# A change to a kernel

A Trainium2 kernel in raw Bass. Each change is traced through the code before it is run; then its result is given, and at the end why.

## The inputs

From the reference program:

~~~python
kernel_name = 'mk_decoder_postln_d2_seqx_r4_061b62'
~~~

The reference program's inputs, by name, type and shape:

~~~text
x: float32 [8, 256, 256]
ctx_1024: float32 [8, 256, 256]
L0_attn_norm1_w: float32 [256]
L0_attn_norm1_b: float32 [256]
L0_attn_wq: float32 [256, 256]
L0_attn_bq: float32 [256]
L0_attn_wk: float32 [256, 256]
L0_attn_bk: float32 [256]
L0_attn_wv: float32 [256, 256]
L0_attn_bv: float32 [256]
L0_attn_wg: float32 [256, 256]
L0_attn_bg: float32 [256]
L0_attn_wo: float32 [256, 256]
L0_attn_bo: float32 [256]
L0_attn_gn_w: float32 [256]
L0_attn_gn_b: float32 [256]
L0_attn_norm2_w: float32 [256]
L0_attn_norm2_b: float32 [256]
L0_attn_w_in: float32 [256, 1364]
L0_attn_b_in: float32 [1364]
L0_attn_w_out: float32 [682, 256]
L0_attn_b_out: float32 [256]
L0_xattn_w_q: float32 [256, 256]
L0_xattn_b_q: float32 [256]
L0_xattn_w_k: float32 [256, 256]
L0_xattn_b_k: float32 [256]
L0_xattn_w_v: float32 [256, 256]
L0_xattn_b_v: float32 [256]
L0_xattn_w_o: float32 [256, 256]
L0_xattn_b_o: float32 [256]
L0_ffn_W_r: float32 [256, 256]
L0_ffn_W_k: float32 [256, 256]
L0_ffn_W_v: float32 [256, 256]
L0_ffn_mu_r: float32 [256]
L0_ffn_mu_k: float32 [256]
L1_attn_W_qkv: float32 [256, 768]
L1_attn_b_qkv: float32 [768]
L1_attn_W_out: float32 [256, 256]
L1_attn_b_out: float32 [256]
L1_attn_rel_emb_k: float32 [129, 16]
L1_attn_rel_emb_v: float32 [129, 16]
L1_xattn_igate_w: float32 [4, 768]
L1_xattn_igate_b: float32 [4]
L1_xattn_fgate_w: float32 [4, 768]
L1_xattn_fgate_b: float32 [4]
L1_xattn_out_w: float32 [256]
L1_ffn_w_q: float32 [256, 2048]
L1_ffn_bn_gamma: float32 [2048]
L1_ffn_bn_beta: float32 [2048]
L1_ffn_keys: float32 [8, 64, 2, 128]
L1_ffn_down_embed: float32 [4096, 256]
L1_ffn_up_embed: float32 [4096, 256]
~~~

## The kernel

This version passes the check below. Parts that the changes do not touch are left out, as marked.

~~~python
from contextlib import ExitStack
import concourse.bass as bass
from concourse import mybir
import numpy as np
P = 128
BATCHES = 8
SEQ = 256
D = 256
DC = D // P
TT = SEQ // P
HEADS = 16
HD = D // HEADS
GROUPS = 4
# ... lines 14 to 55 left out
def tiles(b):
    return b[:].rearrange("p (t d) -> p t d", t=2)
# ... lines 58 to 87 left out
def retention_layer(nc, mem, bank, ident_in, x_in, x_out, w, nb):
    def sb(name, shape, dt=F32):
        return mem.enter_context(nc.sbuf_tensor("ret_" + name, [P] + shape, dt))
# ... lines 91 to 106 left out
    VW = 32
    qT, kT = sb("qT", [2, 2, DC, SEQ]), sb("kT", [2, DC, SEQ])
    v, gate = sb("v", [2, TT, HEADS, VW]), sb("gate", [2, TT, D])
    rU = sb("rU", [2, GROUPS, SEQ])
    NS = 8
    SCORE_BANKS = (1, 2, 5, 6)
    probs = sb("probs", [NS, 512])
# ... lines 114 to 140 left out
    with nc.Block() as block:
# ... lines 142 to 198 left out
        def _(act):
            act.wait_ge(loaded, 16 * len(loads))
            act.wait_ge(consts, 1)
            with act.Fori(0, nb // 2) as i:
# ... lines 203 to 217 left out
                for u in range(2):
                    for h in range(HEADS):
                        act.wait_ge(probs_ready, (2 * i + u) * HEADS + h + 1)
                        nc.scalar.activation(probs[:, h % NS, P:256], bank[SCORE_BANKS[h % 4]][:, P:256],
                                             ACT.Copy).then_inc(far_ready, 1)
# ... lines 223 to 228 left out
                for u in range(2):
                    act.wait_ge(gT_mm, 2 * i + u + 1)
                    nc.scalar.activation(gT[:, u], tiles(bank[4 * u + 1]), ACT.Copy).then_inc(gT_ready, 1)
# ... lines 232 to 242 left out
        def _(dve):
            dve.wait_ge(loaded, 16 * len(loads))
            with dve.Fori(0, nb // 2) as i:
# ... lines 246 to 267 left out
                for u in range(2):
                    for h in range(HEADS):
                        m = (2 * i + u) * HEADS + h + 1
                        dve.wait_ge(s_mm, m)
                        dve.tensor_tensor(own_keys(probs[:, h % NS]), own_keys(bank[SCORE_BANKS[h % 4]][:]),
# ... lines 273 to 279 left out
                for u in range(2):
                    dve.wait_ge(rU_turned, 2 * i + u + 1)
                    r = [bank[4 * u + 1 + t][:].rearrange("p (h e) -> p h e", e=VW)[:, :, 0:HD] for t in range(TT)]
# ... lines 283 to 337 left out
        def _(pe):
            pe.wait_ge(loaded, 16 * len(loads))
            pe.wait_ge(consts, 1)
            with pe.Fori(0, nb // 2) as i:
# ... lines 342 to 354 left out
                for u in range(2):
# ... lines 356 to 371 left out
                    def values(g):
                        if g == 0:
                            pe.wait_ge(v_faded, n + 1)
                        pe.wait_ge(far_ready, n * HEADS + 4 * g + 4)
                        for t in range(TT):
                            for k in range(4):
                                h, j = 4 * g + k, 32 * k
                                r = tiles(bank[4 * u + 3 * (g // 2)])[j:j + VW, g % 2, :]
                                last = pe.matmul(r[:, t * P:256], v[:, u, t, h, :],
                                                 probs[:, h % NS, 256 * t:256 * t + 256 - P * t],
                                                 start=t == 0, stop=t == TT - 1)
                        return last
                    scores(0)
                    for g in range(GROUPS):
                        if g + 1 < GROUPS:
                            scores(g + 1)
                        last = values(g)
                    last.then_inc(ret_mm, 1)
                for u in range(2):
                    pe.wait_ge(rU_ready, 2 * i + u + 1)
                    for t in range(TT):
                        for g in range(GROUPS):
# ... lines 394 to 423 left out
def cross_attention_layer(nc, mem, bank, ident_in, x_in, x_out, w, nb):
    def sb(name, shape, dt=F32):
        return mem.enter_context(nc.sbuf_tensor("xat_" + name, [P] + shape, dt))
# ... lines 427 to 429 left out
    VW = 32
    XS = 6
    RING = 6
    UNITS = GROUPS * nb
# ... lines 434 to 443 left out
    v = sb("v", [3, TT, HEADS, VW])
    mx, nmxT = sb("mx", [2, TT, HEADS]), sb("nmxT", [2, SEQ])
    probs = sb("probs", [2, 4, TT, SEQ])
    oU, rsum = sb("oU", [2, GROUPS, SEQ]), sb("rsum", [TT, HEADS])
# ... lines 448 to 457 left out
    sk_mm, probs_ready, values_mm, oU_ready, oU_turned = (sem("sk_mm"), sem("probs_ready"), sem("values_mm"),
                                                          sem("oU_ready"), sem("oU_turned"))
# ... lines 460 to 466 left out
    STEPS = range(-4, UNITS + 10)
    def unit(k):
        return k if 0 <= k < UNITS else None
    def batch(k):
        return k // GROUPS if k % GROUPS == 0 and 0 <= k // GROUPS < nb else None
    def first_of(s):
        return unit(s)
    def second_of(s):
        return unit(s - 5)
    def values_of(s):
        return unit(s - 6)
    def x_turn_of(s):
        return batch(s + 4)
    def kv_of(s):
        return batch(s + 3)
    def q_of(s):
        return batch(s + 1)
    def mx_turn_of(s):
        return batch(s - 4)
    def oU_turn_of(s):
        return batch(s - 10)
    def o_turn_of(s):
        return batch(s - 11)
    def out_of(s):
        return batch(s - 12)
    def head(U, r):
        return (U // GROUPS,) + place(4 * (U % GROUPS) + r)
# ... lines 494 to 498 left out
    with nc.Block() as block:
        @block.sync
        def _(sp):
# ... lines 502 to 507 left out
            for s in STEPS:
# ... lines 509 to 514 left out
                if (b := mx_turn_of(s)) is not None:
                    sp.wait_ge(nmxT_ready, b + 1)
                    for g in range(GROUPS):
# ... lines 518 to 526 left out
        def _(pool):
# ... lines 528 to 537 left out
            for s in STEPS:
# ... lines 539 to 546 left out
        def _(act):
# ... lines 548 to 555 left out
            for s in STEPS:
                if (b := mx_turn_of(s)) is not None:
                    act.wait_ge(mx_turned, b + 1)
                    if b >= 2:
                        act.wait_ge(nmx_placed[b % 2], GROUPS * 16 * (b // 2))
                    nc.scalar.activation(nmxT[0:HEADS, b % 2, :], work[0:HEADS, 0:SEQ], ACT.Copy, scale=-1.0)\
                        .then_inc(nmxT_ready, 1)
                if (b := x_turn_of(s)) is not None:
# ... lines 564 to 566 left out
                    nc.scalar.activation(xT[:, b % 2], tiles(work), ACT.Copy).then_inc(xT_ready, 1)
# ... lines 568 to 577 left out
                if (U := values_of(s)) is not None:
                    b = U // GROUPS
                    act.wait_ge(values_mm, U + 1)
                    if b >= 2 and U % GROUPS == 0:
                        act.wait_ge(oU_turned, TT * (b - 1))
                    nc.scalar.activation(oU[:, b % 2, U % GROUPS], tiles(sums)[:, U % 2], ACT.Copy)\
                        .then_inc(oU_ready, 1)
                if (U := second_of(s)) is not None:
                    for r in range(4):
                        act.wait_ge(sk_mm, 4 * U + r + 1)
                        if r == 0 and U >= 2:
                            act.wait_ge(values_mm, U - 1)
                        nc.scalar.activation(probs[:, U % 2, r], tiles(second_bank(U, r)), ACT.Exp)\
                            .then_inc(probs_ready, 1)
                if (b := o_turn_of(s)) is not None:
# ... lines 593 to 595 left out
                    nc.scalar.activation(oT[:, b % 2], tiles(work), ACT.Copy).then_inc(oT_ready, 1)
        @block.vector
        def _(dve):
            dve.wait_ge(loaded, 16 * len(loads))
            dve.wait_ge(consts, 1)
            def part_of_o(b, t):
                dve.wait_ge(oU_turned, TT * b + t + 1)
                parts = work[:].rearrange("p (h e) -> p h e", e=VW)
# ... lines 604 to 607 left out
            for s in STEPS:
                if (U := first_of(s)) is not None:
                    b = U // GROUPS
                    for r in range(4):
                        dve.wait_ge(sq_mm, 4 * U + r + 1)
                        if b >= 2 and U % GROUPS == 0 and r == 0:
                            dve.wait_ge(mx_turned, b - 1)
                        dve.tensor_reduce(mx[:, b % 2, :, 4 * (U % GROUPS) + r], tiles(first_bank(U, r)), AX.X,
                                          ALU.max).then_inc(max_taken, 1)
                if (b := kv_of(s)) is not None:
                    dve.wait_ge(v_mm, b + 1)
                    if b >= 3:
                        dve.wait_ge(values_mm, GROUPS * (b - 2))
# ... lines 621 to 642 left out
        def _(pe):
            pe.wait_ge(loaded, 16 * len(loads))
            pe.wait_ge(consts, 1)
            def first(U):
                b = U // GROUPS
# ... lines 648 to 661 left out
            def second(U):
                b = U // GROUPS
                pe.wait_ge(nmx_placed[b % 2], GROUPS * 16 * (b // 2 + 1))
                for t in range(TT):
                    for r in range(4):
# ... lines 667 to 669 left out
                        if t == 0 and r >= 2:
                            pe.wait_ge(max_taken, min(4 * (U + 5) + r - 1, 4 * UNITS))
# ... lines 672 to 676 left out
            def values(U):
                b, g = U // GROUPS, U % GROUPS
                pe.wait_ge(v_ready, b + 1)
                pe.wait_ge(probs_ready, 4 * U + 4)
                if U >= 1:
                    pe.wait_ge(oU_ready, U)
                for c in range(TT):
                    for r in range(4):
                        last = pe.matmul(tiles(sums)[VW * r:VW * r + VW, U % 2], v[:, b % 3, c, 4 * g + r, :],
                                         probs[:, U % 2, r, c, :], start=c == 0, stop=c == TT - 1)
                last.then_inc(values_mm, 1)
# ... lines 688 to 722 left out
            def turn_oU(b, t, m):
                if t == 0:
                    pe.wait_ge(oU_ready, GROUPS * (b + 1))
# ... lines 726 to 730 left out
                for g in range(GROUPS):
                    last = pe.transpose(work[:, g * P:g * P + P], oU[:, b % 2, g, t * P:t * P + P], ident[:])
                last.then_inc(oU_turned, 1)
# ... lines 734 to 742 left out
            for s in STEPS:
                m = s // GROUPS
# ... lines 745 to 754 left out
                if (U := values_of(s)) is not None:
                    values(U)
# ... lines 757 to 768 left out
def channel_mix_layer(nc, mem, bank, ident_in, x_in, x_out, w, nb):
    def sb(name, shape, dt=F32):
        return mem.enter_context(nc.sbuf_tensor("mix_" + name, [P] + shape, dt))
# ... lines 772 to 778 left out
    before, mixed = sb("before", [2, 2, DC, SEQ]), sb("mixed", [2, 2, DC, SEQ])
# ... lines 780 to 790 left out
    with nc.Block() as block:
# ... lines 792 to 807 left out
        def _(act):
            act.wait_ge(loaded, 16 * len(loads))
            act.wait_ge(consts, 1)
            with act.Fori(0, nb // 2) as i:
                for u in range(2):
                    act.wait_ge(turned, 2 * i + u + 1)
                    nc.scalar.activation(shifted[:, u, :, 1:SEQ + 1], tiles(bank[4 * u]), ACT.Copy)\
                        .then_inc(xT_ready, 1)
                for u in range(2):
                    act.wait_ge(xT_ready, 2 * i + u + 1)
                    for k in range(2):
                        for c in range(DC):
                            last = nc.scalar.activation(before[:, u, k, c, :], shifted[:, u, c, 0:SEQ], ACT.Copy,
# ... lines 821 to 865 left out
                    for g in range(DC):
                        last = project(pe, tiles(bank[4 * u + 2])[:, g], wk[:, :, g * P:g * P + P], mixed[:, u, 1])
                    last.then_inc(k_mm, 1)
                    by_token(pe, tiles(bank[4 * u + 1]), mixed[:, u, 0], wr).then_inc(r_mm, 1)
                for u in range(2):
                    pe.wait_ge(k_act_ready, 2 * i + u + 1)
                    by_token(pe, tiles(bank[4 * u + 3]), k_act[:, u], wv).then_inc(v_mm, 1)
def relative_attention_layer(nc, mem, bank, ident_in, x_in, x_out, w, nb):
    def sb(name, shape, dt=F32):
        return mem.enter_context(nc.sbuf_tensor("rel_" + name, [P] + shape, dt))
    def sem(name):
        return nc.alloc_semaphore("rel_" + name)
    SCALE = HD ** -0.5
    REACH = 64
    BAND = P + REACH - 1
    NEAR = P + REACH
    ROW = 512
    WIDE = 640
    VW = 32
    UNITS = GROUPS * nb
    PW = 2 * ROW
    ident = sb("ident", [P])
    wq, wk, wv, wo = (sb(n, [DC, D]) for n in ("wq", "wk", "wv", "wo"))
    cols, bo = sb("cols", [8]), sb("bo", [D])
    bq, bk, bv, far_v = cols[:, 0:2], cols[:, 2:4], cols[:, 4:6], cols[:, 6:8]
    own, minus_own, bq_own = sb("own", [2]), sb("minus_own", [2]), sb("bq_own", [2, DC])
    reach_k, band_k = sb("reach_k", [2 * P - 1]), sb("band_k", [TT, BAND])
    near_v, base_v, band_v = sb("near_v", [TT, HD]), sb("base_v", [TT, HD]), sb("band_v", [TT, VW])
    const_in, const_row = sb("const_in", [TT, DC, P]), sb("const_row", [TT, D])
    XS = 6
    xin, xT = sb("xin", [XS, TT, D]), sb("xT", [2, DC, SEQ])
    qT, kT, v = sb("qT", [2, 2, DC, SEQ]), sb("kT", [2, DC, SEQ]), sb("v", [3, TT, HEADS, VW])
# ... lines 898 to 904 stand in the diff
    half = sb("half", [2])
    st, mv, ve, rs = sb("st", [2, TT, 6]), sb("mv", [2, TT, 2]), sb("ve", [2, 2]), sb("rs", [2, 2])
    qr_rows = [nc.dram_tensor(f"rel_qr_rows{k}", (P, 2, PW), F32, kind="Internal").ap() for k in range(2)]
    p_rows = [nc.dram_tensor(f"rel_p_rows{k}", (P, 2, PW), F32, kind="Internal").ap() for k in range(2)]
    loaded, consts, const_mm, const_ready = sem("loaded"), sem("consts"), sem("const_mm"), sem("const_ready")
    x_loaded, stored = [sem(f"x_loaded{k}") for k in range(XS)], [sem(f"stored{k}") for k in range(2)]
    turned, xT_ready, q_mm, k_mm, v_mm = sem("turned"), sem("xT_ready"), sem("q_mm"), sem("k_mm"), sem("v_mm")
    q_ready, k_ready, v_ready, xbo_ready = sem("q_ready"), sem("k_ready"), sem("v_ready"), sem("xbo_ready")
    qr_mm, qr_act, qr_dve = sem("qr_mm"), sem("qr_act"), sem("qr_dve")
    qr_saved, bias_loaded = [sem(f"qr_saved{k}") for k in range(2)], [sem(f"bias_loaded{k}") for k in range(2)]
    s_mm, summed_ready, probs_ready = sem("s_mm"), sem("summed_ready"), sem("probs_ready")
    p_saved, dist_loaded = [sem(f"p_saved{k}") for k in range(2)], [sem(f"dist_loaded{k}") for k in range(3)]
    far_ready, pT_mm, pT_act, pT_dve = sem("far_ready"), sem("pT_mm"), sem("pT_act"), sem("pT_dve")
    wT_mm, wT_dve, wT_act, values_mm, oU_ready = (sem("wT_mm"), sem("wT_dve"), sem("wT_act"), sem("values_mm"),
                                                  sem("oU_ready"))
    oU_turned, o_ready, o_turned, oT_ready, o_mm = (sem("oU_turned"), sem("o_ready"), sem("o_turned"),
                                                    sem("oT_ready"), sem("o_mm"))
    x_used, var, rstd, y_ready = sem("x_used"), sem("var"), sem("rstd"), sem("y_ready")
    zero = w["ext_v"].shape[0] // 2
    loads = [(ident[:], ident_in), (cols[:], w["cols"]), (bo[:], w["bo"].partition_broadcast(P)),
             (own[:], w["own"]), (wq[:], w["wq"]), (wk[:], w["wk"]), (wv[:], w["wv"]), (wo[:], w["wo"])]
    loads += [(reach_k[a * HD:a * HD + HD], w["ext_kT"][:, zero - P + 1:zero + P]) for a in range(P // HD)]
    loads += [(near_v[0:P - 1, 0], w["ext_v"][zero - REACH + 1:zero + REACH]),
              (near_v[P - 1:P, 0], w["ext_v"][zero - REACH:zero - REACH + 1]),
              (near_v[0:1, 1], w["ext_v"][zero + REACH:zero + REACH + 1]),
# ... lines 930 to 936 stand in the diff
        return k // GROUPS if k % GROUPS == 0 and 0 <= k // GROUPS < nb else None
    def scores_of(s):
        return unit(s + 1)
    def table_of(s):
# ... lines 941 to 958 stand in the diff
        row = qr[:, U % 2, r // 2, :, r % 2]
        return bass.AP(row.tensor, row.offset, [list(row.ap[0]), [2 * (BAND + P), TT], [2, BAND]])
    with nc.Block() as block:
        @block.sync
        def _(sp):
            for b in range(2):
                sp.dma_start(xin[:, b], batch_of(x_in, b)).then_inc(x_loaded[b], 16)
            load_all(sp, loaded, loads)
            for b in range(2, XS):
                sp.dma_start(xin[:, b], batch_of(x_in, b)).then_inc(x_loaded[b], 16)
            for s in STEPS:
                if (U := turn_of(s)) is not None:
                    sp.wait_ge(p_saved[U % 2], 16 * (U // 2 + 1))
                    if U >= 3:
                        sp.wait_ge(wT_mm, 2 * (U - 2))
                    for t, first in ((0, 2 * NEAR), (1, 0)):
                        skewed = bass.AP(p_rows[U % 2].tensor, first, [[2 * PW + 2, P], [PW, 2], [1, 2 * NEAR]])
                        sp.dma_start(by_dist[:, U % 3, t, :, 0:NEAR].rearrange("p h k e -> p h (k e)"), skewed)\
                            .then_inc(dist_loaded[U % 3], 16)
                if (U := unit(s + 2)) is not None:
                    sp.wait_ge(qr_saved[U % 2], 16 * (U // 2 + 1))
                    if U >= 2:
                        sp.wait_ge(summed_ready, 4 * (U - 1))
                    for t, first in ((0, 2 * (P - 1)), (1, 2 * (2 * P + REACH - 2))):
                        skewed = bass.AP(qr_rows[U % 2].tensor, first, [[2 * PW - 2, P], [PW, 2], [1, 2 * NEAR]])
                        sp.dma_start(bias[:, U % 2, t, :, REACH * t:REACH * t + NEAR]
                                     .rearrange("p h k e -> p h (k e)"), skewed).then_inc(bias_loaded[U % 2], 16)
                if (b := out_of(s - 1)) is not None:
                    sp.wait_ge(y_ready, b + 1)
                    sp.dma_start(batch_of(x_out, b), yout[:, b % 2]).then_inc(stored[b % 2], 16)
                    if b + XS < nb:
                        sp.wait_ge(x_used, b + 1)
                        sp.dma_start(xin[:, b % XS], batch_of(x_in, b + XS)).then_inc(x_loaded[b % XS], 16)
                if (U := scores_of(s)) is not None:
# ... lines 993 to 995 left out
                    sp.dma_start(p_rows[U % 2], probs[:, U % 2, :, REACH:REACH + ROW]
# ... lines 997 to 1007 left out
        def _(pool):
            pool.memset(half[:], -0.5)
            pool.memset(qr[:], 0.0)
            pool.memset(probs[:], 0.0)
            pool.memset(bias[:], 0.0)
            pool.memset(v[:], 1.0)
            pool.memset(band_v[:], 0.0)
            pool.wait_ge(loaded, 16 * len(loads))
            pool.tensor_scalar(minus_own[:], own[:], -SCALE, None, ALU.mult)
            pool.drain()
            pool.tensor_tensor(bq_own[:], bq.unsqueeze(1).broadcast_to([P, 2, DC]), over(minus_own[:], DC), ALU.mult)
            for t, far in ((0, 2 * P - 2), (1, 0)):
                pool.tensor_scalar(band_k[:, t], reach_k[:, REACH * t:REACH * t + BAND], reach_k[:, far:far + 1], None,
                                   ALU.subtract)
            pool.tensor_tensor(band_v[:, :, 0:HD], near_v[:], base_v[:], ALU.subtract)
            pool.drain()
            for t in range(TT):
                last = pool.tensor_scalar(const_in[:, t], over(bv, P), far_v[:, t:t + 1], None, ALU.add)
            last.then_inc(consts, 1)
            pool.wait_ge(const_ready, 1)
            for s in STEPS:
                if (b := x_turn_of(s - 1)) is not None:
                    pool.wait_ge(turned, b + 1)
                    pool.tensor_tensor(xin[:, b % XS], xin[:, b % XS], const_row[:], ALU.add).then_inc(xbo_ready, 1)
                if (b := out_of(s - 1)) is not None:
                    pool.wait_ge(var, b + 1)
                    pool.tensor_tensor(rs[:, b % 2], ve[:, b % 2], half[:], ALU.pow).then_inc(rstd, 1)
        @block.scalar
        def _(act):
            act.wait_ge(loaded, 16 * len(loads))
            act.wait_ge(consts, 1)
            def exponentials(U, r):
                act.wait_ge(summed_ready, 4 * U + r + 1)
                if r == 0 and U >= 2:
                    act.wait_ge(pT_mm, 4 * (U - 1))
                    act.wait_ge(p_saved[U % 2], 16 * (U // 2))
                for t, at in ((0, WIDE - SEQ), (1, 0)):
                    last = nc.scalar.activation(probs[:, U % 2, r // 2, at:at + SEQ, r % 2], summed[:, r, t], ACT.Exp,
                                                bias=low[:, r, t:t + 1], scale=-1.0)
# ... lines 1047 to 1055 stand in the diff
                    act.wait_ge(turned, b + 1)
                    if b >= 2:
                        act.wait_ge(v_mm, b - 1)
                    nc.scalar.activation(xT[:, b % 2], tiles(bank[0]), ACT.Copy).then_inc(xT_ready, 1)
                if (b := project_of(s - 1)) is not None:
                    act.wait_ge(q_mm, b + 1)
                    if b >= 2:
                        act.wait_ge(s_mm, 4 * GROUPS * (b - 1))
                    for par in range(2):
                        for c in range(DC):
                            last = nc.scalar.activation(qT[:, b % 2, par, c, :], tiles(bank[0])[:, c, :], ACT.Identity,
                                                        bias=bq_own[:, par, c:c + 1], scale=minus_own[:, par:par + 1])
                    last.then_inc(q_ready, 1)
                    act.wait_ge(k_mm, b + 1)
                    for c in range(DC):
                        last = nc.scalar.activation(kT[:, b % 2, c, :], tiles(bank[1])[:, c, :], ACT.Identity,
                                                    bias=bk[:, c:c + 1])
                    last.then_inc(k_ready, 1)
                if (b := o_turn_of(s - 1)) is not None:
                    act.wait_ge(o_turned, b + 1)
                    if b >= 2:
                        act.wait_ge(o_mm, b - 1)
                    nc.scalar.activation(oT[:, b % 2], tiles(bank[3]), ACT.Copy).then_inc(oT_ready, 1)
                if (U := turn_of(s)) is not None:
                    keep_turned(U, 0)
                if (U := scores_of(s)) is not None:
                    exponentials(U, 0)
                if (U := turn_of(s)) is not None:
                    keep_turned(U, 2)
# ... lines 1085 to 1095 stand in the diff
                if (U := table_of(s)) is not None:
                    if U >= 2:
                        act.wait_ge(qr_saved[U % 2], 16 * (U // 2))
                    for r in range(2):
# ... lines 1100 to 1112 stand in the diff
            dve.wait_ge(const_mm, 1)
            dve.tensor_tensor(const_row[:], tiles(bank[0]), bo[:].unsqueeze(1).broadcast_to([P, TT, D]), ALU.add)\
                .then_inc(const_ready, 1)
            def add_bias(U, r):
                dve.wait_ge(s_mm, 4 * U + r + 1)
                if r == 0:
                    dve.wait_ge(bias_loaded[U % 2], 32 * (U // 2 + 1))
                if U >= 1:
                    dve.wait_ge(probs_ready, 4 * (U - 1) + r + 1)
                for t in range(TT):
                    last = dve.tensor_tensor_reduce(summed[:, r, t], tiles(bank[r])[:, t],
                                                    bias[:, U % 2, t, r // 2, :, r % 2], 1.0, 3.0e38, ALU.add, ALU.min,
                                                    low[:, r, t:t + 1])
# ... lines 1126 to 1134 stand in the diff
                dve.tensor_reduce(rows[:, 0, :, :, NEAR], rows[:, 0, :, :, 0:REACH + 1], AX.X, ALU.add)
                dve.tensor_reduce(rows[:, 1, :, :, 0], rows[:, 1, :, :, P:NEAR], AX.X, ALU.add).then_inc(far_ready, 1)
            for s in STEPS:
                if (b := project_of(s - 1)) is not None:
                    dve.wait_ge(v_mm, b + 1)
                    if b >= 3:
                        dve.wait_ge(values_mm, GROUPS * (b - 2))
                    dve.tensor_copy(v[:, b % 3, :, :, 0:HD].rearrange("p t h e -> p (t h) e"),
                                    bank[2][:].rearrange("p (a e) -> p a e", e=HD)).then_inc(v_ready, 1)
                if (b := gather_of(s - 1)) is not None:
                    dve.wait_ge(oU_turned, b + 1)
                    if b >= 2:
                        dve.wait_ge(o_turned, b - 1)
                    for t in range(TT):
                        parts = bank[1 + t][:].rearrange("p (h e) -> p h e", e=VW)
                        dve.reciprocal(rsum[:, t], parts[:, :, HD])
                        dve.drain()
                        last = dve.tensor_tensor(o[:, b % 2, t].rearrange("p (h e) -> p h e", e=HD),
                                                 parts[:, :, 0:HD], over(rsum[:, t], HD), ALU.mult)
                    last.then_inc(o_ready, 1)
                if (b := out_of(s - 1)) is not None:
                    dve.wait_ge(o_mm, b + 1)
                    dve.wait_ge(xbo_ready, b + 1)
                    if b >= 2:
                        dve.wait_ge(stored[b % 2], 16 * (b // 2))
                    dve.tensor_tensor(yout[:, b % 2], tiles(bank[0]), xin[:, b % XS], ALU.add).then_inc(x_used, 1)
                    dve.drain()
                    row_stats(dve, yout[:, b % 2], st[:, b % 2], mv[:, b % 2], ve[:, b % 2]).then_inc(var, 1)
                if (U := scores_of(s)) is not None:
                    add_bias(U, 0)
                if (U := turn_of(s)) is not None:
# ... lines 1166 to 1184 stand in the diff
                if (U := table_of(s)) is not None:
                    if U >= 2:
                        dve.wait_ge(qr_saved[U % 2], 16 * (U // 2))
                    for r in range(2, 4):
# ... lines 1189 to 1194 stand in the diff
            pe.wait_ge(consts, 1)
            for t in range(TT):
                for c in range(DC):
                    last = pe.matmul(tiles(bank[0])[:, t], const_in[:, t, c], wo[:, c], start=c == 0, stop=c == DC - 1)
            last.then_inc(const_mm, 1)
            pe.wait_ge(const_ready, 1)
            def scores(U, s):
                b = U // GROUPS
                pe.wait_ge(q_ready, b + 1)
                pe.wait_ge(k_ready, b + 1)
                if (n := x_turn_of(s - 1)) is not None:
                    pe.wait_ge(xT_ready, n + 1)
                if (n := project_of(s - 1)) is not None:
                    pe.wait_ge(q_ready, n + 1)
                    pe.wait_ge(k_ready, n + 1)
                    pe.wait_ge(v_ready, n + 1)
                if (n := gather_of(s - 1)) is not None:
                    pe.wait_ge(o_ready, n + 1)
                if (n := o_turn_of(s - 1)) is not None:
                    pe.wait_ge(oT_ready, n + 1)
                if (n := out_of(s - 1)) is not None:
                    pe.wait_ge(x_used, n + 1)
                last_table = min(U + 1, UNITS - 1)
                for t in range(TT):
                    for r in range(4):
                        _, c, par, at = head(U, r)
                        if t == 0:
                            pe.wait_ge((qr_act, qr_dve)[r // 2], 2 * last_table + r % 2 + 1)
                            if U >= 1:
                                pe.wait_ge(summed_ready, 4 * (U - 1) + r + 1)
                        last = pe.matmul(tiles(bank[r])[:, t], qT[at:at + ROWS, b % 2, par, c, t * P:t * P + P],
                                         kT[at:at + ROWS, b % 2, c, :], start=True, stop=True)
                        if t == TT - 1:
                            last.then_inc(s_mm, 1)
            def table(U, s):
                b = U // GROUPS
# ... lines 1231 to 1243 left out
                                         qT[at:at + ROWS, b % 2, par, c, t * P:t * P + P],
                                         band_k[at:at + ROWS, t], start=True, stop=True)
                        if t == TT - 1:
                            last.then_inc(qr_mm, 1)
            def turn_probs(U, r):
                pe.wait_ge(probs_ready, 4 * U + r + 1)
                if 2 * U + r // 2 >= 1:
                    pe.wait_ge((pT_act, pT_dve)[r % 2], 2 * U + r // 2)
                for c in range(TT):
                    for t, first in ((0, WIDE - SEQ), (1, 0)):
                        at = first + c * P
                        last = pe.transpose(bank[4 + r % 2][:, (2 * c + t) * P:(2 * c + t) * P + P],
                                            probs[:, U % 2, r // 2, at:at + P, r % 2], ident[:])
                last.then_inc(pT_mm, 1)
            def turn_dist(U, k):
                pe.wait_ge(far_ready, U + 1)
                if k == 1:
                    pe.wait_ge(wT_dve, U + 1)
                elif U >= 1:
                    pe.wait_ge(wT_act, U)
                for e in range(2):
                    for t, first in ((0, REACH + 1), (1, 0)):
                        last = pe.transpose(bank[6][:, (2 * e + t) * P:(2 * e + t) * P + P],
                                            by_dist[:, U % 3, t, k, first:first + P, e], ident[:])
                last.then_inc(wT_mm, 1)
            def values(U):
                b, g = U // GROUPS, U % GROUPS
                pe.wait_ge(v_ready, b + 1)
                pe.wait_ge(pT_act, 2 * U + 2)
                pe.wait_ge(pT_dve, 2 * U + 2)
                if U >= 1:
                    pe.wait_ge(oU_ready, U)
# ... lines 1276 to 1282 stand in the diff
                for t in range(TT):
                    for r in range(4):
                        last = pe.matmul(acc[VW * r:VW * r + VW, t * P:t * P + P], band_v[:, t],
                                         wT[:, U % 2, r // 2, r % 2, t * P:t * P + P], start=False, stop=t == TT - 1)
                last.then_inc(values_mm, 1)
            def all_read(s):
                if (n := min(s + 4, UNITS)) >= 1:
                    pe.wait_ge(qr_act, 2 * n)
                    pe.wait_ge(qr_dve, 2 * n)
                if (n := min(s + 2, UNITS)) >= 1:
                    pe.wait_ge(summed_ready, 4 * n)
            for s in STEPS:
                if (U := scores_of(s)) is not None:
                    scores(U, s)
                if (U := turn_of(s)) is not None:
# ... lines 1298 to 1313 stand in the diff
                    turn(pe, tiles(bank[0]), xin[:, b % XS], ident).then_inc(turned, 1)
                if (b := gather_of(s)) is not None:
                    all_read(s)
                    pe.wait_ge(oU_ready, GROUPS * (b + 1))
                    for t in range(TT):
                        for g in range(GROUPS):
                            last = pe.transpose(bank[1 + t][:, g * P:g * P + P], oU[:, b % 2, g, t * P:t * P + P],
                                                ident[:])
                    last.then_inc(oU_turned, 1)
                if (b := project_of(s)) is not None:
                    all_read(s)
                    pe.wait_ge(xT_ready, b + 1)
                    for k, wt, done in ((0, wq, q_mm), (1, wk, k_mm)):
                        for g in range(DC):
                            last = project(pe, tiles(bank[k])[:, g], wt[:, :, g * P:g * P + P], xT[:, b % 2])
                        last.then_inc(done, 1)
                    by_token(pe, tiles(bank[2]), xT[:, b % 2], wv).then_inc(v_mm, 1)
                if (b := o_turn_of(s)) is not None:
                    all_read(s)
                    pe.wait_ge(o_ready, b + 1)
                    turn(pe, tiles(bank[3]), o[:, b % 2], ident).then_inc(o_turned, 1)
                if (b := out_of(s)) is not None:
                    all_read(s)
                    pe.wait_ge(oT_ready, b + 1)
                    by_token(pe, tiles(bank[0]), oT[:, b % 2], wo).then_inc(o_mm, 1)
def mlstm_layer(nc, mem, bank, ident_in, x_in, x_out, w, nb):
    NH, DH = 4, 64
    def sb(name, shape, dt=F32, rows=P):
        return mem.enter_context(nc.sbuf_tensor("mls_" + name, [rows] + shape, dt))
    def sem(name):
        return nc.alloc_semaphore("mls_" + name)
    ident, mask, minus = sb("ident", [P]), sb("mask", [384]), sb("minus", [NH, P], rows=NH)
    w_gate, w_ctx = sb("w_gate", [3, DC, 2, NH]), sb("w_ctx", [DC, 2, NH])
# ... lines 1347 to 1381 left out
    with nc.Block() as block:
# ... lines 1383 to 1414 left out
        def _(act):
            act.wait_ge(loaded, 16 * len(loads))
            act.wait_ge(consts, 1)
            with act.Fori(0, nb // 2) as i:
                for u in range(2):
                    act.wait_ge(turned, 2 * i + u + 1)
                    nc.scalar.activation(xT[:, u], tiles(bank[4 * u]), ACT.Copy).then_inc(xT_ready, 1)
                    act.wait_ge(c_loaded[u], 32 * (i + 1))
                    nc.scalar.activation(v[:, u, :, :, 0:DH], cin[:, u].rearrange("p t (h e) -> p t h e", e=DH),
                                         ACT.Copy).then_inc(v_ready, 1)
# ... lines 1425 to 1599 left out
def peer_layer(nc, mem, bank, ident_in, x_in, x_out, w, nb):
# ... lines 1601 to 1606 left out
    def sb(name, shape, dt=F32, c=mem):
        return c.enter_context(nc.sbuf_tensor("per_" + name, [P] + shape, dt))
# ... lines 1609 to 1615 left out
    with ExitStack() as pre:
# ... lines 1617 to 1635 left out
        with nc.Block() as block:
# ... lines 1637 to 1651 left out
            def _(act):
                act.wait_ge(cov_mm, 1)
                nc.scalar.activation(cov[:], tiles(bank[1]), ACT.Copy, scale=1.0 / TOKENS).then_inc(cov_ready, 1)
                act.wait_ge(mean_turned, 1)
                for c in range(DC):
                    last = nc.scalar.activation(neg_mean[:, c:c + 1], bank[2][:, c * P:c * P + 1], ACT.Copy,
# ... lines 1658 to 1660 left out
                for k in range(2):
                    last = nc.scalar.activation(b_sim[:, k * 512:k * 512 + 512], bank[6 + k][:], ACT.Copy)
                last.then_inc(bias_copied, 1)
                for c in range(DC):
                    act.wait_ge(wsim_mm, c + 1)
                    for k in range(2):
                        last = nc.scalar.activation(w_sim[:, c, k * 512:k * 512 + 512], bank[2 * c + k][:], ACT.Copy)
# ... lines 1668 to 1761 left out
    UNITS = SEQ // 16
# ... lines 1763 to 1765 left out
    with nc.Block() as block:
# ... lines 1767 to 1789 left out
        def _(act):
            with act.Fori(0, nb // 2) as i:
                for u in range(2):
# ... lines 1793 to 1796 left out
                    nc.scalar.activation(xT[:, u], tiles(bank[2]), ACT.Copy).then_inc(xT_ready, 1)
# ... lines 1798 to 1806 left out
                for u in range(2):
                    for t in range(TT):
                        act.wait_ge(picks_turned, 2 * (2 * i + u) + t + 1)
                        for k in range(3):
                            last = nc.scalar.activation(picksT[:, u, k, t * P:t * P + P, :],
                                                        over(bank[2][:, k * P:k * P + P], 4), ACT.Copy)
                        last.then_inc(picksT_ready, 1)
        @block.vector
        def _(dve):
# ... lines 1816 to 1891 left out
            def weigh(i, u, k):
                n = 2 * i + u
                dve.wait_ge(weights_mm, n * UNITS + k + 1)
# ... lines 1895 to 1899 left out
            with dve.Fori(0, nb // 2) as i:
# ... lines 1901 to 1903 left out
                for u in range(2):
                    hot(i, u, 0)
                    for k in range(CHUNKS):
                        if k + 1 < CHUNKS:
                            if k >= 1:
                                dve.wait_ge(weights_mm, (2 * i + u) * UNITS + 2 * k)
# ... lines 1910 to 1922 left out
        def _(pe):
            with pe.Fori(0, nb // 2) as i:
# ... lines 1925 to 1958 left out
                def through_up(u, t, part):
                    if part == 0:
                        pe.wait_ge(weighted, (2 * i + u) * UNITS + (t + 1) * UNITS // TT)
# ... lines 1962 to 1965 left out
                for u in range(2):
                    n = 2 * i + u
                    for k in range(UNITS):
                        if k % 2 == 0:
                            pe.wait_ge(hot_ready, n * CHUNKS + k // 2 + 1)
                        if k >= 2 or u == 1:
                            pe.wait_ge(weighted, n * UNITS + k - 1)
# ... lines 1973 to 1978 left out
                        if k >= UNITS // 2:
                            through_up(u, 0, k - UNITS // 2)
                        elif u == 1:
                            last = through_up(0, 1, k)
                            if k == UNITS // 2 - 1:
# ... lines 1984 to 2017 left out
    both = np.stack([padded(w_in[:, :HID], HC * P), padded(w_in[:, HID:], HC * P)], 1)
# ... lines 2019 to 2102 left out
        bank = [banks.enter_context(nc.psum_tensor(f"bank{k}", [P, 512], F32)) for k in range(8)]
# ... lines 2104 to 2129 left out
~~~

## The check

Each version is built for the chip and then run in the instruction-level simulator with its race detector on. The run must end, and the outputs must be finite and agree with the reference within bounds. A version can fail by a data race, a semaphore race, a deadlock, NaN or inf, wrong values, a read of memory that it has not written, or a refusal by the build. The simulator fills memory that was never written with NaN and refuses most reads of bytes that still belong to an earlier tile.

## Change 1, to the kernel above

~~~diff
--- before.py
+++ after.py
@@ -898,7 +898,7 @@
     qr = sb("qr", [2, 2, ROW, 2])
     bias = sb("bias", [2, TT, 2, SEQ, 2])
     summed, low = sb("summed", [4, TT, SEQ]), sb("low", [4, TT])
-    probs, pT = sb("probs", [2, 2, WIDE, 2]), sb("pT", [3, 4, TT, SEQ])
+    probs, pT = sb("probs", [2, 2, WIDE, 2]), sb("pT", [4, 4, TT, SEQ])
     by_dist, wT = sb("by_dist", [3, TT, 2, NEAR + 1, 2]), sb("wT", [2, 2, 2, SEQ])
     oU, rsum = sb("oU", [2, GROUPS, SEQ]), sb("rsum", [TT, HEADS])
     o, oT, yout = sb("o", [2, TT, D]), sb("oT", [2, DC, SEQ]), sb("yout", [2, TT, D])
@@ -930,7 +930,7 @@
               (near_v[1:P, 1], w["ext_v"][zero - REACH + 1:zero + REACH])]
     loads += [(base_v[:, t], w["ext_v"][row:row + 1].partition_broadcast(P))
               for t, row in ((0, zero + REACH), (1, zero - REACH))]
-    STEPS = range(-6, UNITS + 6)
+    STEPS = range(-6, UNITS + 7)
     def unit(k):
         return k if 0 <= k < UNITS else None
     def batch(k):
@@ -941,18 +941,20 @@
         return unit(s + 3)
     def turn_of(s):
         return unit(s)
+    def dist_of(s):
+        return unit(s - 2)
     def values_of(s):
-        return unit(s - 2)
+        return unit(s - 3)
     def x_turn_of(s):
         return batch(s + 6)
     def project_of(s):
         return batch(s + 5)
     def gather_of(s):
-        return batch(s - 6)
+        return batch(s - 7)
     def o_turn_of(s):
-        return batch(s - 7)
+        return batch(s - 8)
     def out_of(s):
-        return batch(s - 8)
+        return batch(s - 9)
     def head(U, r):
         return (U // GROUPS,) + place(4 * (U % GROUPS) + r)
     def table_cut(U, r):
@@ -1047,9 +1049,9 @@
                 last.then_inc(probs_ready, 1)
             def keep_turned(U, r):
                 act.wait_ge(pT_mm, 4 * U + r + 1)
-                if U >= 3:
-                    act.wait_ge(values_mm, U - 2)
-                nc.scalar.activation(pT[:, U % 3, r].rearrange("p c s -> p (c s)"), bank[4][:], ACT.Copy)\
+                if U >= 4:
+                    act.wait_ge(values_mm, U - 3)
+                nc.scalar.activation(pT[:, U % 4, r].rearrange("p c s -> p (c s)"), bank[4][:], ACT.Copy)\
                     .then_inc(pT_act, 1)
             for s in STEPS:
                 if (b := x_turn_of(s - 1)) is not None:
@@ -1085,11 +1087,12 @@
                 if (U := scores_of(s)) is not None:
                     exponentials(U, 1)
                 if (U := values_of(s)) is not None:
-                    act.wait_ge(wT_mm, 2 * U + 2)
-                    if U >= 2:
-                        act.wait_ge(values_mm, U - 1)
-                    nc.scalar.activation(wT[:, U % 2, 1].rearrange("p r s -> p (r s)"), bank[6][:], ACT.Copy)\
-                        .then_inc(wT_act, 1)
+                    b = U // GROUPS
+                    act.wait_ge(values_mm, U + 1)
+                    if b >= 2 and U % GROUPS == 0:
+                        act.wait_ge(oU_turned, b - 1)
+                    nc.scalar.activation(oU[:, b % 2, U % GROUPS], tiles(bank[7])[:, U % 2], ACT.Copy)\
+                        .then_inc(oU_ready, 1)
                 if (U := scores_of(s)) is not None:
                     exponentials(U, 2)
                     exponentials(U, 3)
@@ -1100,13 +1103,12 @@
                         act.wait_ge(qr_mm, 4 * U + r + 1)
                         nc.scalar.activation(table_cut(U, r), bank[r][:, 0:2 * BAND]
                                              .rearrange("p (t k) -> p t k", t=TT), ACT.Copy).then_inc(qr_act, 1)
-                if (U := values_of(s)) is not None:
-                    b = U // GROUPS
-                    act.wait_ge(values_mm, U + 1)
-                    if b >= 2 and U % GROUPS == 0:
-                        act.wait_ge(oU_turned, b - 1)
-                    nc.scalar.activation(oU[:, b % 2, U % GROUPS], tiles(bank[7])[:, U % 2], ACT.Copy)\
-                        .then_inc(oU_ready, 1)
+                if (U := dist_of(s)) is not None:
+                    act.wait_ge(wT_mm, 2 * U + 2)
+                    if U >= 2:
+                        act.wait_ge(values_mm, U - 1)
+                    nc.scalar.activation(wT[:, U % 2, 1].rearrange("p r s -> p (r s)"), bank[6][:], ACT.Copy)\
+                        .then_inc(wT_act, 1)
         @block.vector
         def _(dve):
             dve.wait_ge(loaded, 16 * len(loads))
@@ -1126,9 +1128,9 @@
                 last.then_inc(summed_ready, 1)
             def keep_turned(U, r):
                 dve.wait_ge(pT_mm, 4 * U + r + 1)
-                if U >= 3:
-                    dve.wait_ge(values_mm, U - 2)
-                dve.tensor_copy(pT[:, U % 3, r].rearrange("p c s -> p (c s)"), bank[5][:]).then_inc(pT_dve, 1)
+                if U >= 4:
+                    dve.wait_ge(values_mm, U - 3)
+                dve.tensor_copy(pT[:, U % 4, r].rearrange("p c s -> p (c s)"), bank[5][:]).then_inc(pT_dve, 1)
             def far_sums(U):
                 dve.wait_ge(dist_loaded[U % 3], 32 * (U // 3 + 1))
                 rows = by_dist[:, U % 3].rearrange("p t h k e -> p t h e k")
@@ -1166,19 +1168,11 @@
                     keep_turned(U, 1)
                 if (U := scores_of(s)) is not None:
                     add_bias(U, 1)
-                if (U := values_of(s)) is not None:
-                    dve.wait_ge(wT_mm, 2 * U + 1)
-                    if U >= 2:
-                        dve.wait_ge(values_mm, U - 1)
-                    dve.tensor_copy(wT[:, U % 2, 0].rearrange("p r s -> p (r s)"), bank[6][:]).then_inc(wT_dve, 1)
                 if (U := scores_of(s)) is not None:
                     add_bias(U, 2)
+                    add_bias(U, 3)
                 if (U := turn_of(s)) is not None:
                     keep_turned(U, 3)
-                if (U := unit(s - 1)) is not None:
-                    far_sums(U)
-                if (U := scores_of(s)) is not None:
-                    add_bias(U, 3)
                 if (b := out_of(s - 1)) is not None:
                     dve.wait_ge(rstd, b + 1)
                     normalise(dve, yout[:, b % 2], yout[:, b % 2], mv[:, b % 2], rs[:, b % 2])[-1].then_inc(y_ready, 1)
@@ -1189,6 +1183,13 @@
                         dve.wait_ge(qr_mm, 4 * U + r + 1)
                         dve.tensor_copy(table_cut(U, r), bank[r][:, 0:2 * BAND]
                                         .rearrange("p (t k) -> p t k", t=TT)).then_inc(qr_dve, 1)
+                if (U := dist_of(s)) is not None:
+                    dve.wait_ge(wT_mm, 2 * U + 1)
+                    if U >= 2:
+                        dve.wait_ge(values_mm, U - 1)
+                    dve.tensor_copy(wT[:, U % 2, 0].rearrange("p r s -> p (r s)"), bank[6][:]).then_inc(wT_dve, 1)
+                if (U := unit(s - 1)) is not None:
+                    far_sums(U)
         @block.tensor
         def _(pe):
             pe.wait_ge(loaded, 16 * len(loads))
@@ -1276,7 +1277,7 @@
                 acc = tiles(bank[7])[:, U % 2]
                 for c in range(TT):
                     for r in range(4):
-                        pe.matmul(acc[VW * r:VW * r + VW], v[:, b % 3, c, 4 * g + r, :], pT[:, U % 3, r, c, :],
+                        pe.matmul(acc[VW * r:VW * r + VW], v[:, b % 3, c, 4 * g + r, :], pT[:, U % 4, r, c, :],
                                   start=c == 0, stop=False)
                 pe.wait_ge(wT_dve, U + 1)
                 pe.wait_ge(wT_act, U + 1)
@@ -1298,16 +1299,15 @@
                     turn_probs(U, 0)
                     turn_probs(U, 1)
                 if (U := values_of(s)) is not None:
-                    turn_dist(U, 0)
+                    values(U)
                 if (U := turn_of(s)) is not None:
                     turn_probs(U, 2)
                     turn_probs(U, 3)
-                if (U := values_of(s)) is not None:
-                    turn_dist(U, 1)
                 if (U := table_of(s)) is not None:
                     table(U, s)
-                if (U := values_of(s)) is not None:
-                    values(U)
+                if (U := dist_of(s)) is not None:
+                    turn_dist(U, 0)
+                    turn_dist(U, 1)
                 if (b := x_turn_of(s)) is not None:
                     all_read(s)
                     pe.wait_ge(x_loaded[b % XS], 16 * (b // XS + 1))
~~~

### Trace

1. The hunks in order.
- `pT` grows from 3 to 4 slots (+8 KiB per partition).
- `STEPS` ends at `UNITS + 7`.
- `dist_of(s)=unit(s-2)` is new. `values_of` moves to `s-3`, `gather_of` to `s-7`, `o_turn_of` to `s-8` and `out_of` to `s-9`. `x_turn_of` (`s+6`) and `project_of` (`s+5`) stay.
- ACT `keep_turned` uses `U % 4` and waits for `values_mm` at `U-3`.
- ACT: the `oU` copy (bank 7) moves between the exponentials, and the `wT[...,1]` copy (bank 6) moves to the end under `dist_of`.
- DVE `keep_turned` changes likewise. `add_bias(U,3)` comes before `keep_turned(U,3)`. The `wT[...,0]` copy and `far_sums` move to the end.
- PE: `values` reads `pT[:, U % 4]` and is issued between the probability turns. Both `turn_dist` calls follow `table`.

2. Does the new `pT` slot rule hold? Unit 4 reuses slot 0 and waits for `values_mm` >= 1, which is the end of `values(0)`. That is issued at step 3, and the copy is at step 4. Unit 31 uses slot 3 and waits for 28, so `values(27)` is done. `values(U)` waits for `pT_act` and `pT_dve` at `2 * U + 2`. Writer and reader agree on `% 4`.

3. Are `wT` and bank 6 guarded? `turn_dist(U, 0)` waits for `wT_act` >= U, and `turn_dist(U, 1)` for `wT_dve` >= U+1, so bank 6 is read before each overwrite. At step 10, U=8, both copies into slot 0 wait for `values_mm` >= 7, so `values(6)` is done. PE issued `values(7)` earlier in that same step. `values(8)` at step 11 waits for both counters at 9.

4. Is `by_dist` safe with three slots? SP reloads for U=10 after `wT_mm` >= 16, so both turns of unit 7 are complete. Those were issued at PE step 9, and SP waits at step 10. `far_sums(10)` runs at step 11, and `turn_dist(10, ...)` at step 12 waits for `far_ready` >= 11. No cycle forms.

5. Can the reordered queues block one another? Take step 10.
- PE: `scores(11)`, turns of (10,0) and (10,1), `values(7)`, turns of (10,2) and (10,3), `table(13)`, `turn_dist(8,0)` and `(8,1)`, then `all_read(10)` and the x_turn of batch 4.
- ACT: `keep_turned(10,0)`, exponentials (11,0), `keep_turned(10,2)`, exponentials (11,1), the `oU` copy of 7, exponentials 2 and 3, the table copies, the `wT` copy of 8.
- DVE: the out block of batch 0, `add_bias(11,0)`, `keep_turned(10,1)`, the other biases, `keep_turned(10,3)`, `normalise` for batch 0, the table copies, the `wT` copy of 8, `far_sums(9)`.
- `values(7)` needs `oU_ready` >= 7, given by ACT at step 9. `add_bias(11,3)` needs `probs_ready` >= 44, given by unit 10's exponentials at step 9.
- Each printed wait looks to something already issued or earlier in the same step. Part of `table`'s waits is left out.

6. Do bank 7 and `v` hold? `values(U)` waits for `oU_ready` >= U before starting, so ACT has finished reading the bank. `v` slot 0 for batch 3 waits for `values_mm` >= 4. `values(3)` is issued at step 6 and the copy is at DVE step 8. That closes it.

7. Is the tail long enough? With `BATCHES = 8`, `UNITS` is 32. `out_of` gives batch 7 at s=37, and its consumers use `s - 1` at s=38. `range(-6, 39)` reaches 38. `gather_of` for batch 0 is at s=7. ACT makes `oU_ready` 4 at step 6, so the data is there.

8. Which per-batch works now share a step? Residues modulo 4:
- Before: x_turn 2 (bank 0), gather 2 (banks 1 and 2), project 3 (banks 0, 1, 2), o_turn 3 (bank 3), out 0 (bank 0). Every pair in a step used different banks.
- After: x_turn 2, project 3, gather 3, o_turn 0, out 1.
- Gather and project now share both a step and banks 1 and 2.

9. The first meeting is s=7: `gather_of(7)` is batch 0 and `project_of(7)` is batch 3. PE issues gather first: `pe.transpose(bank[1 + t][:, g * P:g * P + P], oU...)` fills all 512 columns of banks 1 and 2. Project follows with `all_read(s)` and `pe.wait_ge(xT_ready, b + 1)`. `all_read(7)` waits for `qr_act` and `qr_dve` at 22 and `summed_ready` at 36. `xT_ready` >= 4 comes from the x_turn of step 6. None of these concerns the gather. The `o_ready` wait sits in `scores`, at PE step 8, after the projections. `project(pe, tiles(bank[1])...)` and `by_token(pe, tiles(bank[2])...)` therefore overwrite both banks.

10. Does DVE read before the overwrite, making this a race? At DVE step 8 the `project_of(s - 1)` block is first: `dve.wait_ge(v_mm, b + 1)`, value 4. The Trainium skill's tensor engine page says matmuls start and complete in program order, so `v_mm` at 4 means the K and V projections have both landed. Only then does DVE reach `oU_turned` >= 1, `dve.reciprocal(rsum[:, t], parts[:, :, HD])` and the product. DVE thus always reads batch 3's keys from bank 1 and its values from bank 2. The PE-to-DVE accesses are ordered, yet the contents are wrong on every schedule. The next PE writes, in `scores` at step 8, wait for `o_ready`.

11. Is a bank conflict also possible? ACT reads bank 1 for `kT` after `k_mm`, while DVE reads it after `v_mm` and the `v` copy; nothing orders the two reads. The skill's PSUM page counts read against read as a collision. ACT has a lead of the whole V projection plus one DVE copy, so overlap is possible but not certain.

12. What reaches the output? `o` for batch 0 becomes projected keys or values divided by a projected entry. The bytes are written and the divisors are ordinary nonzero numbers, so the results stay finite. The same happens at s=11, 15, 19 and 23 for batches 1 to 4. Only batches 5 to 7 have a gather step without a projection.

13. Weighing: the pipeline moves of `pT`, `wT` and `by_dist` are covered by their waits. Shifting gather by one step lands it on the projection's step and banks, and the attention result of five batches is lost on every schedule. The ACT/DVE read overlap in bank 1 is a lesser, timing-dependent alternative. The forecast is finite wrong values.

Verdict before the run: it gives wrong values (chance of passing: 3 in 100).

### Result

The version failed with a data race.

~~~text
PsumBankConflict: PSUM bank conflict (core 0): DVE READ(bank1) and the earlier Activation READ(bank1) both use PSUM bank 1, partitions 0-31, and nothing orders them: the earlier instruction is Activation instruction #709 and engine DVE is only synchronized with Activation instructions through #702.
Prior Instruction I-5175 : ACT Activation out=[dt.float32@rel_kT_set+768:[[1024, 128], [1, 256]]] in=[dt.float32@bank1_set+256:[[512, 128], [1, 256]], dt.float32@rel_cols_set+3:[[8, 128], [1, 1]], 1, 0] func=ActivationFunctionType.Identity  update:S[rel_k_ready]++1
Current Instruction I-6249 : DVE Reciprocal wait:S[rel_oU_turned]>=1 out=[dt.float32@rel_rsum_set:[[32, 128], [1, 16]]] in=[dt.float32@bank1_set+16:[[512, 128], [32, 16]]] 
~~~

## Trying a fix

Step 11 found it, on the meeting in steps 8 and 9: Activation #709 is the second `kT` copy, bank1+256, and DVE's `Reciprocal` after `rel_oU_turned` >= 1 is ordered only through #702. Only `gather_of` must leave the projection's step; a wait would keep step 10's overwrite.

~~~diff
--- before.py
+++ after.py
@@ -951,5 +951,5 @@
         return batch(s + 5)
     def gather_of(s):
-        return batch(s - 7)
+        return batch(s - 6)
     def o_turn_of(s):
         return batch(s - 8)
~~~

Gather of batch 0 moves to step 6, after `values(3)`; ACT's `oU` copy of that step precedes the table copies that `all_read` awaits, so no cycle appears. The `o_ready` wait in `scores` at step 7 then precedes the projection. Gather shares its step only with x_turn on bank 0; o_turn and out keep separate steps, and slots of `o` and `xin` have margin. Left-out waits in `table` remain the main risk. Chance of passing: 87 in 100.

The patched version passed the check.

The run confirms that the patched version passes the check; it was not run on a chip. The patch cures both the unordered reads and the overwrite. It gives up the gather's one-step delay. "Only `gather_of` must leave" is too strong: moving the projection would also part them. "a wait would keep step 10's overwrite" holds for a DVE wait on `k_ready`; PE waiting for `o_ready` before that projection would deadlock against DVE's earlier `v_mm` wait.

## Why change 1 failed

By the Trainium skill's PSUM page, two engines on one bank and quadrant must be ordered, reads included: overlapping reads raise `PSUM_COLLISION` and mostly return wrong data. Whether they overlap on a chip is not run; the overwrite alone gives wrong values there on any schedule (not run). Before the change, `scores` stood between both stages in either direction, waiting for `o_ready` after a gather and `k_ready` after a projection. The change put both stages into one step with no `scores` between them, and DVE's own waits on `v_mm` and `oU_turned` do not cover ACT's read of bank 1, which `k_ready` reports.

The trace in hindsight. Steps 8 to 10 reached the shared banks, and step 11 found the reported pair: "nothing orders the two reads". The forecast failed in steps 11 and 13, which called the overlap "possible but not certain" and ranked it below the wrong values. That assumed the detector needs an overlap in time. The message reports missing order, so the pair is certain at this read, before any output is compared.

Step 10 asked whether this was a race and answered only for PE against DVE. Step 11's lead for ACT also left out its four `qT` activations, which come before `act.wait_ge(k_mm, b + 1)`.

Step 12's claim of finite results rests on no printed value. The second fault, the overwrite, is absent from the patched version: PE waits for `o_ready` in `scores` at s=7 before it projects.

To carry over. When a change shifts stages of a software pipeline, recompute which stages share a step and a PSUM bank, and check every pair of engines that use the same bank and quadrant, for reads or writes, for a semaphore order. Check also that a result in the bank is read before a later stage on the same engine overwrites it. An unordered pair found this way ranks ahead of wrong values in a run with the race detector on, even if both accesses are reads.
